# A change to a kernel

A Trainium2 kernel in raw Bass. Each change is traced through the code before it is run; then its result is given, and at the end why.

## The inputs

From the reference program:

~~~python
kernel_name = 'mk_conv_attn_hybrid_d4_conv_nchw1024_r4_a5df83'
~~~

The reference program's inputs, by name, type and shape:

~~~text
x: float32 [4, 256, 16, 16]
L0_conv_w1: float32 [64, 256, 1, 1]
L0_conv_gn1_scale: float32 [64]
L0_conv_gn1_bias: float32 [64]
L0_conv_w_off: float32 [27, 64, 3, 3]
L0_conv_b_off: float32 [27]
L0_conv_w2: float32 [64, 64, 3, 3]
L0_conv_gn2_scale: float32 [64]
L0_conv_gn2_bias: float32 [64]
L0_conv_w3: float32 [256, 64, 1, 1]
L0_conv_gn3_scale: float32 [256]
L0_conv_gn3_bias: float32 [256]
L1_conv_in_proj_w: float32 [768, 256]
L1_conv_in_proj_b: float32 [768]
L1_conv_dw_w: float32 [256, 1, 3]
L1_conv_dw_b: float32 [256]
L1_conv_dbc_w: float32 [34, 256]
L1_conv_dbc_b: float32 [34]
L1_conv_A_log: float32 [2, 8]
L1_conv_Dparam: float32 [2]
L1_conv_mobius: float32 [2, 4]
L1_conv_out_proj_w: float32 [256, 256]
L1_conv_out_proj_b: float32 [256]
L2_attn_w_qkv: float32 [256, 768]
L2_attn_w_proj: float32 [256, 256]
L2_attn_b_proj: float32 [256]
L2_ffn_gate_w: float32 [8, 256]
L2_ffn_w1: float32 [8, 512, 256]
L2_ffn_w2: float32 [8, 256, 512]
L2_ffn_w3: float32 [8, 512, 256]
L3_attn_Wq: float32 [256, 256]
L3_attn_Wk: float32 [256, 256]
L3_attn_Wv: float32 [256, 256]
L3_attn_Wo: float32 [256, 256]
L3_attn_bo: float32 [256]
L3_ffn_Wg: float32 [256, 8]
L3_ffn_W1: float32 [8, 256, 1024]
L3_ffn_W2: float32 [8, 256, 1024]
L3_ffn_W3: float32 [8, 1024, 256]
~~~

## The kernel

This version passes the check below. Parts that the changes do not touch are left out, as marked.

~~~python
from contextlib import ExitStack
import numpy as np
import concourse.bass as bass
from concourse import mybir
F32 = mybir.dt.float32
BF16 = mybir.dt.bfloat16
I32 = mybir.dt.int32
U32 = mybir.dt.uint32
ACT = mybir.ActivationFunctionType
ALU = mybir.AluOpType
AX_X = mybir.AxisListType.X
P = 128
B, C, HW = 4, 256, 16
# ... lines 14 to 20 left out
S = 8
# ... lines 22 to 24 left out
HALF = P // 2
MAXBLK = ((2 * TOK + E * (HALF - 1)) // HALF + 1) // 2
BANK = 512
class GroupNorm:
    def __init__(self, name, sb, sem, parts, cols, eps):
# ... lines 30 to 32 left out
        self.square = sb(f"{name}_square", [parts, cols])
# ... lines 34 to 46 left out
    def partition_moments(self, dve):
# ... lines 48 to 52 left out
        dve.tensor_tensor(self.square[:], self.moments[:, :, 0], self.moments[:, :, 0],
                          ALU.mult).then_inc(self.s_moments, 1)
        dve.wait_ge(self.s_moments, 2)
        dve.tensor_tensor(self.moments[:, :, 1], self.moments[:, :, 1], self.square[:],
# ... lines 57 to 61 left out
    def variance(self, dve, psum):
# ... lines 63 to 65 left out
        dve.tensor_tensor(self.square[:], self.group[:, :, 0], self.group[:, :, 0],
                          ALU.mult).then_inc(self.s_var, 1)
        dve.wait_ge(self.s_var, 2)
        dve.scalar_tensor_tensor(self.var[:], self.group[:, :, 1], self.eps, self.square[:],
# ... lines 70 to 107 left out
        self.before = take(NT, N)
# ... lines 109 to 184 left out
def deformable_conv(nc, sem, sbuf, psum, k):
    with ExitStack() as ctx:
# ... lines 187 to 250 left out
        def _(sp):
# ... lines 252 to 254 left out
            for dst, src in ((pair, k.dram["pair"]), (gn64, k.dram["gn64"]), (w_off, k.dram["w_off"]), (b_off, k.dram["b_off"]),
                             (grid, k.dram["grid"]), (iota, k.dram["iota"]), (w2, k.dram["w2"]), (k.ident_sb, k.dram["ident"]),
# ... lines 257 to 272 left out
        def _(dve):
# ... lines 274 to 349 left out
            xs = x[:].rearrange("p t b n -> p (t b) n")
            for i in range(CT * B):
                dve.scalar_tensor_tensor(pre[:, i, :], psum[:, i // 2, (i % 2) * N:(i % 2) * N + N],
                                         g3.scale[:, i:i + 1], xs[:, i, :], ALU.mult, ALU.add).then_inc(s_pre, 1)
# ... lines 354 to 418 left out
        def _(pe):
# ... lines 420 to 460 left out
            for b in range(B):
                for j in range(BANKS):
# ... lines 463 to 470 left out
                    for a in range(GROUP):
                        s, tap = (GROUP * j + a) // TAPS, (GROUP * j + a) % TAPS
                        for t in range(NT):
                            last = pe.transpose(psum[:, J % 4, a * N + P * t:a * N + P * t + P],
                                                weights[:, b % 2, t, tap, P * s:P * s + P], k.ident_sb[:])
# ... lines 476 to 489 left out
def selective_scan(nc, sem, sbuf, psum, k):
# ... lines 491 to 493 left out
    with ExitStack() as ctx:
# ... lines 495 to 506 left out
        xs = sb("xs", [P, CT, B, N + 2])
# ... lines 508 to 572 left out
        PAIRS = HEADS * B // 2
# ... lines 574 to 587 left out
        def _(pool):
            pool.memset(xs[:, :, :, 0:1], 0.0).then_inc(s_zero, 1)
            pool.memset(xs[:, :, :, N + 1:N + 2], 0.0).then_inc(s_zero, 1)
# ... lines 591 to 606 left out
        def _(dve):
# ... lines 608 to 611 left out
            for t in range(CT):
                dve.wait_ge(s_silu, t + 1)
                dve.wait_ge(s_zero, 2)
                dve.tensor_scalar(conv[:, t], xs[:, t, :, 0:N], dw[:, t, 0:1], dw[:, t, 3:4], ALU.mult, ALU.add).then_inc(s_cv, 1)
                dve.wait_ge(s_cv, 3 * t + 1)
                dve.scalar_tensor_tensor(conv[:, t], xs[:, t, :, 1:N + 1], dw[:, t, 1:2], conv[:, t],
                                         ALU.mult, ALU.add).then_inc(s_cv, 1)
                dve.wait_ge(s_cv, 3 * t + 2)
                dve.scalar_tensor_tensor(conv[:, t], xs[:, t, :, 2:N + 2], dw[:, t, 2:3], conv[:, t],
# ... lines 621 to 721 left out
        def _(act):
            act.wait_ge(s_w_in, 16 * 3)
            act.activation(warm[:], b_in[:], ACT.Silu)
            def silu_in(i):
                act.wait_ge(s_in, i + 1)
                source = psum[:, BANKS_IN[i]:BANKS_IN[i] + 2, :].rearrange("p a n -> p (a n)")
                if i < CT:
                    target = xs[:, i, :, 1:N + 1]
# ... lines 730 to 783 left out
        def _(pe):
            for h in range(HEADS):
                for r in range(NT):
                    for t in range(NT):
                        last = pe.transpose(psum[:, 4 + h, N * r + P * t:N * r + P * t + P],
                                            order[:, h, t, P * r:P * r + P], k.ident_sb[:])
# ... lines 790 to 811 left out
            for i in range(TT // 2):
                for a in range(2):
                    for t in range(CT):
                        last = pe.transpose(psum[:, i, C * a + P * t:C * a + P * t + P],
                                            xf[:, t, P * (2 * i + a):P * (2 * i + a) + P], k.ident_sb[:])
# ... lines 817 to 842 left out
            def sum_states(i):
# ... lines 844 to 847 left out
                pe.matmul(psum[:, 6 + pair % 2, :], k.ident_sb[:], prod[:, i % DEEP, :],
                          start=(s == 0), stop=(s == S - 1)).then_inc(s_acc, 1)
            def spread(i, row, bank, done):
                h, half = i // S // 2, i // S % 2
                pe.matmul(psum[:, bank + i % 2, :], select[:, row * S + i % S, :],
# ... lines 853 to 872 left out
            for i in range(TT // 2):
                for a in range(2):
                    for t in range(CT):
                        last = pe.transpose(psum[:, i, C * a + P * t:C * a + P * t + P],
                                            k.x1[:, t].rearrange("p b n -> p (b n)")[:, P * (2 * i + a):P * (2 * i + a) + P],
                                            k.ident_sb[:])
                last.then_inc(s_x1t, 1)
            pe.wait_ge(s_ys, PAIRS)
            for i in range(TT // 2):
                pe.wait_ge(s_x1o, i + 1)
                for a in range(2):
                    for h in range(HEADS):
                        last = pe.transpose(psum[:, i, C * a + P * h:C * a + P * h + P],
                                            y_scan[:, h, P * (2 * i + a):P * (2 * i + a) + P], k.ident_sb[:])
# ... lines 887 to 944 left out
def square_identity(pe, k, bank, times):
    for _ in range(times):
        pe.matmul(bank[:, 0:P], k.ident_sb[:], k.ident_sb[:], start=True, stop=True)
# ... lines 948 to 971 left out
def attention(nc, sem, sbuf, psum, k, w, causal, tag, prefetch):
    with ExitStack() as ctx:
# ... lines 974 to 1222 left out
        def _(pe):
            def turn_image(i):
                pe.wait_ge(ln.s_out, 2 * i + 2)
                for t in range(CT):
                    for a in range(2):
                        last = pe.transpose(psum[:, 4 + i, N * t + P * a:N * t + P * a + P],
                                            normed[:, 2 * i + a, P * t:P * t + P], k.ident_sb[:])
# ... lines 1230 to 1283 left out
            def turn_maxima(g, taken):
# ... lines 1285 to 1287 left out
                for t in range(NT):
                    last = pe.transpose(psum[0:GROUP, 0, P * t:P * t + P], maxima[:, g, t, :], k.ident_sb[:])
# ... lines 1290 to 1325 left out
            def turn_contexts(g):
                pe.wait_ge(s_raw, g + 1)
                for a in range(NT):
                    for j in range(NT):
                        last = pe.transpose(psum[:, 6 + g % 2, N * a + P * j:N * a + P * j + P],
                                            raw[:, g % 2, N * j + P * a:N * j + P * a + P], k.ident_sb[:])
                last.then_inc(s_ct, 1)
            def turn_back(g):
                pe.wait_ge(s_div, g + 1)
                for a in range(NT):
                    last = pe.transpose(psum[:, 6 + g % 2, P * a:P * a + P], ctx_t[:, g % 2, a, :], k.ident_sb[:])
# ... lines 1337 to 1377 left out
CHUNK = 512
CHUNK_COLS = 2 * CT * CHUNK + CHUNK // P * C
RING_CHUNKS = 6
PAIRED = (MAXBLK + 1) // 2 * 2
HALVES = TOK // HALF
# ... lines 1383 to 1388 left out
def experts_ffn(nc, sem, sbuf, psum, k, w, chunks, s_loaded, tag, finish=None):
    RING_EXPERTS = RING_CHUNKS // chunks
    with ExitStack() as ctx:
# ... lines 1392 to 1399 left out
        earlier = sb("earlier", [P, 2, P], BF16)
# ... lines 1401 to 1439 left out
        xs = sb("xs", [P, 2, C])
        x_t = sb("x_t", [P, 2, CT, P])
        silu = sb("silu", [P, 2, CHUNK])
        gated = sb("gated", [P, 2, CHUNK])
# ... lines 1444 to 1470 left out
        s_g = sm("gated")
# ... lines 1472 to 1481 left out
        X_BANK, Y_BANK, G_BANK = 7, 6, 4
        block = ctx.enter_context(nc.Block())
        PAIRS = MAXBLK // 2 - 1
# ... lines 1485 to 1512 left out
        def _(pool):
# ... lines 1514 to 1521 left out
            def load_x(j, odd, turned=None):
# ... lines 1523 to 1527 left out
                pool.indirect_dma_start(out=xs[:, odd, :], out_offset=None, in_=k.rows_in,
# ... lines 1529 to 1553 left out
        def _(dve):
# ... lines 1555 to 1593 left out
            step(dve.tensor_scalar(base[:], base[:], float(HALF), None, ALU.mult))
# ... lines 1595 to 1634 left out
            def gate(q, b):
                dve.wait_ge(s_up, 2 * q + 2)
                dve.wait_ge(s_si, q + 1)
                dve.tensor_tensor(gated[:, b, :], silu[:, b, :], psum[:, 2 * b + 1, :], ALU.mult).then_inc(s_g, 1)
            def take_x(j, b):
                dve.wait_ge(s_xt, j + 1)
                dve.tensor_copy(x_t[:, b].rearrange("p t n -> p (t n)"), psum[:, X_BANK, 0:C]).then_inc(s_xto, 1)
            def copy_down(j, c, b):
                at = dve.value_load(table[0:1, 0, bass.ds(j, 1), 1:2], min_val=0, max_val=(RING_EXPERTS - 1) * chunks * CHUNK_COLS)
# ... lines 1644 to 1649 left out
                dve.tensor_copy(w_down[:, b, :], k.ring[:, bass.ds(at + start, CHUNK // P * C)]).then_inc(s_wd, 1)
# ... lines 1651 to 1696 left out
        def _(act):
# ... lines 1698 to 1704 left out
            act.activation(silu[:, 0, 0:1], k.ident_sb[:, 0:1], ACT.Silu)
# ... lines 1706 to 1708 left out
            def take_gated(q, b):
                act.wait_ge(s_gt, q + 1)
                act.activation(gated_t[:, b, :], psum[:, G_BANK + b, :], ACT.Copy).then_inc(s_gto, 1)
            def second_expert(j):
                act.wait_ge(s_table, 1)
                loads = act.value_load(table[0:1, 1, bass.ds(j, 1), 1:2], min_val=16, max_val=16 * E)
                at = act.value_load(table[0:1, 0, bass.ds(j, 1), 1:2], min_val=0,
                                    max_val=(RING_EXPERTS - 1) * chunks * CHUNK_COLS)
                return loads, at
            def copy_up(second, c, side, b):
                loads, at = second
# ... lines 1720 to 1723 left out
                act.activation(w_up[:, b, CT * CHUNK * side:CT * CHUNK * (side + 1)],
                               k.ring[:, bass.ds(at + start, CT * CHUNK)], ACT.Copy).then_inc(s_wu, 1)
            second = second_expert(0)
            for side in range(2):
                copy_up(second, 0, side, 0)
            if chunks == 1:
                second = second_expert(1)
            copy_up(second, chunks - 1, 0, 1)
            silu_of(0, 0)
            copy_up(second, chunks - 1, 1, 1)
            if chunks == 2:
                take_gated(0, 0)
                second = second_expert(1)
                copy_up(second, 0, 0, 0)
                silu_of(1, 1)
                copy_up(second, 0, 1, 0)
            def block_step(i, odd, more=True):
                j = 2 * i + (1 if odd else 2)
                if chunks == 2:
                    second = second_expert(j)
                    take_gated(2 * j - 1, 1)
                    copy_up(second, 1, 0, 1)
                    silu_of(2 * j, 0)
                    copy_up(second, 1, 1, 1)
                    take_gated(2 * j, 0)
                    if more:
                        second = second_expert(j + 1)
                        copy_up(second, 0, 0, 0)
                    silu_of(2 * j + 1, 1)
                    if more:
                        copy_up(second, 0, 1, 0)
                else:
                    take_gated(j - 1, 1 - odd)
                    if more:
                        second = second_expert(j + 1)
                        copy_up(second, 0, 0, 1 - odd)
                    silu_of(j, odd)
                    if more:
                        copy_up(second, 0, 1, 1 - odd)
            block_step(0, 1)
            block_step(0, 0)
            with act.Fori(1, PAIRS) as i:
                block_step(i, 1)
                block_step(i, 0)
            block_step(PAIRS, 1, more=False)
            take_gated(chunks * MAXBLK - 1, 1)
            if finish is not None:
                for i in range(TT // 2):
                    act.wait_ge(s_ft, i + 1)
                    act.activation(k.x1[:, :, i, :], psum[:, i, :].rearrange("p (t n) -> p t n", t=CT), ACT.Copy).then_inc(s_fo, 1)
        @block.tensor
        def _(pe):
            square_identity(pe, k, psum[:, 7, :], 9)
            for i in range(TT // 2):
                if i:
                    square_identity(pe, k, psum[:, 7, :], 3)
                pe.wait_ge(ln.s_out, 2 * i + 2)
                for t in range(CT):
                    for a in range(2):
                        last = pe.transpose(psum[:, i, N * t + P * a:N * t + P * a + P],
                                            normed[:, 2 * i + a, P * t:P * t + P], k.ident_sb[:])
                last.then_inc(s_ht, 1)
            pe.wait_ge(s_w, 16 * 9)
            pe.wait_ge(s_hto, TT // 2)
            for T in range(TT):
                for t in range(CT):
                    last = pe.matmul(psum[:, 4, E * T:E * T + E], h_t[:, t, P * T:P * T + P], gate_w[:, t, :],
                                     start=(t == 0), stop=(t == CT - 1))
            last.then_inc(s_lg, 1)
            pe.wait_ge(s_r, 8)
            ranks = psum[:, 5, 0:TT * E]
            pe.matmul(ranks, earlier[:, 0, :], either[:].rearrange("p t e -> p (t e)"), start=True, stop=False)
            for T in range(TT - 1):
                pe.matmul(ranks[:, E * (T + 1):].rearrange("p (t e) -> p t e", e=E), earlier[:, 1, :],
                          either[:, T:T + 1, :].broadcast_to([P, TT - 1 - T, E]), start=False, stop=(T == TT - 2))
            for T in range(TT):
                last = pe.matmul(psum[:, 6, 0:E], earlier[:, 1, :], either[:, T, :], start=(T == 0), stop=(T == TT - 1))
            last.then_inc(s_rank, 1)
            for c in range(2):
                pe.wait_ge(s_hot, c + 1)
                pe.wait_ge(s_lab, 2 * (c + 1))
                for T in range(TT):
                    last = pe.matmul(psum[:, 7, 0:2 * PAIRED], row_hot[:, c, T, :], label_hot[:, c, T].rearrange("p l b -> p (l b)"),
# ... lines 1807 to 1818 stand in the diff
                    pe.wait_ge(s_wu, 2 * q + side + 1)
                    for t in range(CT):
                        start = CHUNK * (CT * side + t)
                        pe.matmul(psum[0:HALF, 2 * b + side, :], x_t[:, xb, t, 0:HALF],
                                  k.ring[:, bass.ds(at + (CHUNK_COLS * c + start), CHUNK)], start=(t == 0), stop=(t == CT - 1))
                        last = pe.matmul(psum[HALF:P, 2 * b + side, :], x_t[:, xb, t, HALF:P],
                                         w_up[:, b, start:start + CHUNK], start=(t == 0), stop=(t == CT - 1))
                    last.then_inc(s_up, 1)
# ... lines 1827 to 1833 stand in the diff
                pe.wait_ge(s_wd, q + 1)
                for a in range(CHUNK // P):
                    start, stop = c == 0 and a == 0, c == chunks - 1 and a == CHUNK // P - 1
                    column = CHUNK_COLS * c + 2 * CT * CHUNK + C * a
                    pe.matmul(psum[0:HALF, Y_BANK, 0:C], gated_t[:, b, P * a:P * a + HALF],
                              k.ring[:, bass.ds(at + column, C)], start=start, stop=stop)
                    last = pe.matmul(psum[HALF:P, Y_BANK, 0:C], gated_t[:, b, P * a + HALF:P * a + P],
                                     w_down[:, b, C * a:C * a + C], start=start, stop=stop)
                last.then_inc(s_dn[c], 2)
            def ring_column(j):
                return pe.value_load(table[0:1, 0, bass.ds(j, 1), 0:1], min_val=0,
                                     max_val=(RING_EXPERTS - 1) * chunks * CHUNK_COLS)
            pe.wait_ge(s_slot, 1)
            square_identity(pe, k, psum[:, 6, :], 12)
            at = ring_column(0)
            turn_x(0, 0, 16)
            pe.wait_ge(s_xto, 1)
            up(0, 0, 0, at, 0)
            if chunks == 2:
                turn_gated(0, 0)
            turn_x(1, 1, 16)
            if chunks == 2:
                up(1, 0, 1, at, 1)
                down(0, 0, at, 0)
            def block_step(i, odd, at_before, more=True):
                j = 2 * i + (1 if odd else 2)
                at = ring_column(j)
                for c in range(chunks):
                    b = c if chunks == 2 else odd
                    q = chunks * j + c
                    turn_gated(q - 1, 1 - b)
                    if c == chunks - 1 and more:
                        turn_x(j + 1, 1 - odd, 16 * (i + 2))
                    if c == 0:
                        pe.wait_ge(s_xto, j + 1)
                    up(q, odd, b, at, c)
                    if c == chunks - 1:
                        before = j if chunks == 2 else j - 1
                        if above_zero(before):
                            pe.wait_ge(s_y, before)
                    if c == 0:
                        down(q - 1, 1 - b, at_before, chunks - 1)
                    else:
                        down(q - 1, 1 - b, at, c - 1)
                return at
            def turn(i):
                block_step(i, 0, block_step(i, 1, ring_column(2 * i)))
            turn(0)
            with pe.Fori(1, PAIRS) as i:
                turn(i)
            at = block_step(PAIRS, 1, ring_column(2 * PAIRS), more=False)
            turn_gated(chunks * MAXBLK - 1, 1)
            pe.wait_ge(s_y, MAXBLK - 1)
            down(chunks * MAXBLK - 1, 1, at, chunks - 1)
            if finish is not None:
                for i in range(TT // 2):
                    pe.wait_ge(s_t, 4 * (i + 1))
                    for t in range(CT):
                        for a in range(2):
                            last = pe.transpose(psum[:, i, N * t + P * a:N * t + P * a + P],
                                                k.t[:, 2 * i + a, P * t:P * t + P], k.ident_sb[:])
                    last.then_inc(s_ft, 1)
class Shared:
    pass
def _host_arrays(inputs):
    bf16 = mybir.dt.np(BF16)
    f = {n: np.asarray(a) for n, a in inputs.items()}
    a = {}
    def tiles(m, rows=P):
        return np.ascontiguousarray(m.reshape((m.shape[0] // rows, rows) + m.shape[1:]).swapaxes(0, 1))
    def per_image(v):
        return np.repeat(v[..., None], B, axis=-1)
    a["x"] = np.ascontiguousarray(f["x"].reshape(B, CT, P, N).transpose(2, 1, 0, 3))
    a["w1"] = np.tile(tiles(f["L0_conv_w1"].reshape(CB, C).T), (1, 1, 2))
    w_off = f["L0_conv_w_off"].reshape(27, CB, 3, 3).transpose(2, 1, 3, 0)
    a["w_off"] = np.stack([np.concatenate([w_off[0], w_off[1]]), np.concatenate([w_off[2], np.zeros_like(w_off[2])])], 1)
    a["b_off"] = np.tile(f["L0_conv_b_off"].reshape(1, 27), (P, 1))
    w2 = f["L0_conv_w2"].reshape(CB, CB, TAPS).transpose(1, 2, 0).reshape(CB, TAPS * CB)
    a["w2"] = np.concatenate([w2, np.zeros_like(w2)])
    w3 = f["L0_conv_w3"].reshape(C, CB).T
# ... lines 1914 to 1973 left out
    a["steps"] = np.tile(np.arange(0, TOK, HALF, dtype=np.float32), (P, 1))
# ... lines 1975 to 1979 left out
def build(nc, k, out):
    with ExitStack() as ctx:
# ... lines 1982 to 1985 left out
        psum = ctx.enter_context(nc.psum_tensor("psum", [P, 8, BANK], F32))
        k.ident_sb = sb("ident_sb", [P, P])
# ... lines 1988 to 2042 left out
~~~

## The check

Each version is built for the chip and then run in the instruction-level simulator with its race detector on. The run must end, and the outputs must be finite and agree with the reference within bounds. A version can fail by a data race, a semaphore race, a deadlock, NaN or inf, wrong values, a read of memory that it has not written, or a refusal by the build. The simulator fills memory that was never written with NaN and refuses most reads of bytes that still belong to an earlier tile. The race detector takes semaphore waits and drains, with what follows from them, as order. Queue order serves between TensorE's matmuls and transposes, except in the row-tile case below; on another engine it does not order a compute instruction's write after an earlier compute instruction's read, whatever the distance. It also counts as data races, when nothing orders them, two engines on one PSUM bank and 32-partition quadrant, reads included; two matmuls from different row tiles of one tiling mode into one bank and quadrant; and two Pool instructions in which different Q7 cores both read or both write the same 16 partitions, the cores being counted from each operand's start partition. A wait on an engine's compute instruction covers its earlier compute instructions. Most reads of SBUF or PSUM bytes last written under another tensor's name are refused, padding included.

## Change 1, to the kernel above

~~~diff
--- before.py
+++ after.py
@@ -1807,12 +1807,18 @@
                                      start=(c == 0 and T == 0), stop=(c == 1 and T == TT - 1))
             last.then_inc(s_turn, 1)
             pe.wait_ge(s_table, 1)
+            def turn_square(out, square):
+                for at in (0, HALF):
+                    for row in (0, HALF):
+                        last = pe.matmul(out[at:at + HALF, row:row + HALF], square[row:row + HALF, at:at + HALF],
+                                         k.ident_sb[row:row + HALF, row:row + HALF], start=True, stop=True)
+                return last
             def turn_x(j, b, loads):
                 pe.wait_ge(s_x[b], loads)
                 if above_zero(j):
                     pe.wait_ge(s_xto, j)
                 for t in range(CT):
-                    last = pe.transpose(psum[:, X_BANK, P * t:P * t + P], xs[:, b, P * t:P * t + P], k.ident_sb[:])
+                    last = turn_square(psum[:, X_BANK, P * t:P * t + P], xs[:, b, P * t:P * t + P])
                 last.then_inc(s_xt, 1)
             def up(q, xb, b, at, c):
                 for side in range(2):
@@ -1827,7 +1833,7 @@
             def turn_gated(q, b):
                 pe.wait_ge(s_g, q + 1)
                 for a in range(CHUNK // P):
-                    last = pe.transpose(psum[:, G_BANK + b, P * a:P * a + P], gated[:, b, P * a:P * a + P], k.ident_sb[:])
+                    last = turn_square(psum[:, G_BANK + b, P * a:P * a + P], gated[:, b, P * a:P * a + P])
                 last.then_inc(s_gt, 1)
             def down(q, b, at, c):
                 pe.wait_ge(s_gto, q + 1)
~~~

### Trace

1. The diff, hunk by hunk.
 - Hunk 1a adds `turn_square(out, square)`: four `pe.matmul` calls, each with `start=True, stop=True`, over `at` and `row` in (0, 64).
 - Hunk 1b makes `turn_x` call it on `psum[:, X_BANK, ...]` (bank 7) and `xs[:, b, ...]`, twice (t = 0, 1). `last.then_inc(s_xt, 1)` stays.
 - Hunk 2 makes `turn_gated` call it on `psum[:, G_BANK + b, ...]` (banks 4 and 5) and `gated[:, b, ...]`, four times. `last.then_inc(s_gt, 1)` stays.
 - No semaphore, buffer or space changes.

2. Values. Is the result still the transpose? The Trainium skill's TensorE page gives `lhsT.T @ rhs`. For `at` = 64, `row` = 0 the stationary operand is `square[0:64, 64:128]` and the moving operand `k.ident_sb[0:64, 0:64]`. The output `out[64+i, 0+j]` is then square[j, 64+i]. For `row` = 64 the identity block `k.ident_sb[64:128, 64:128]` is the diagonal one, so it is a true identity. The four blocks (0,0), (0,64), (64,0) and (64,64) cover all 128 × 128 outputs once. This closes on `out[at:at + HALF, row:row + HALF]`.

3. Operand legality. Each stationary and moving pair starts on the same partition (0 or 64), and the output starts on partition 0 or 64; all are SBUF inputs with a PSUM output. `xs`, `gated` and `k.ident_sb` are declared without BF16, unlike `earlier`, so the operands of one matmul match in dtype. The widths are 64 columns, inside one bank. Nothing here calls for a refusal.

4. Written bits. Does each `start=True` lose an earlier block? It clears bits, not data, and every block is written once without accumulation. For `at` = 0 the second matmul clears the bits over bank 7, quadrants 0 and 1, while columns 0:64 keep their data. This closes on `start=True, stop=True`, one matmul per block.

5. Cross-engine order in `turn_x`. For j = 0 the call `turn_x(0, 0, 16)` waits `s_x[0]` at 16, and the `xs` bytes come from `pool.indirect_dma_start(out=xs[:, odd, :]`. For j = 1 and later `pe.wait_ge(s_xto, j)` puts the writes after DVE's `dve.tensor_copy(x_t[:, b]..., psum[:, X_BANK, 0:C])` of block j − 1. For `turn_gated` the wait `s_g >= q + 1` covers the producing `gated` write. The reader of the result waits `s_xt >= j + 1` or `s_gt >= q + 1`, raised by the last matmul only; the TensorE page says matmuls complete in program order. The reads by other engines are as well guarded as before.

6. TensorE against itself. What row tiles do the four matmuls use? Each contracts over K = 64. With `row` = 0 the operands lie on partitions 0:64, so the row tile is at row 0; with `row` = 64 they lie on 64:128, so it is at row 64. M = 64 in both, so the tiling mode is one and the same, 64 × 64.
 The order for t = 0 in bank 7 is:
 - (at 0, row 0): partitions 0:64, columns 0:64.
 - (at 0, row 64): partitions 0:64, columns 64:128.
 - (at 64, row 0): partitions 64:128, columns 0:64.
 - (at 64, row 64): partitions 64:128, columns 64:128.
 The first two share bank 7 and quadrants 0 and 1 and come from different row tiles. The last two do so on quadrants 2 and 3.

7. Does anything order the first two? Between them there is no wait: the loop body holds only `pe.matmul`, and the only increment is after the last one. Queue order serves TensorE except across row tiles, which is this case. Disjoint columns do not help: the Trainium skill's PSUM page says different row tiles may not access one bank at the same time, and reports the collision error or silently wrong sums for two such writes into one bank × quadrant. The check counts exactly this pair. The suspicion stands.

8. Comparison with the split matmuls in `up`: `x_t[:, xb, t, 0:HALF]` and `x_t[:, xb, t, HALF:P]` use all 128 partitions for contraction, so they are column tiles with one row tile, and they write different quadrants. They set no precedent for the new form.

9. The remaining place. `turn_gated` repeats the pattern four times per call in bank 4 or 5, with the same unordered pairs; for a = 0, b = 0 the first pair is in bank 4, partitions 0:64.

10. Weighing. Values, legality and semaphore counts close. The row-tile conflict is present on every schedule, first at `turn_x(0, 0, 16)` between `row` = 0 and `row` = 64 with `at` = 0 in bank 7. The forecast is a data race on a PSUM bank, reported before any output is compared.

Verdict before the run: it fails with a data race (chance of passing: 5 in 100).

### Result

The version failed with a data race.

~~~text
PsumBankConflict: PSUM bank conflict (core 0): PE WRITE(psum) and the earlier PE WRITE(psum) both use PSUM bank 7, partitions 0-31, and nothing orders them: the earlier instruction is PE instruction #1208 and engine PE is only synchronized with PE instructions through #1195. PSUM collision: two Tensor Engine matmuls from different row tiles (stationary operands at SBUF partitions 0 and 64, tiling mode 64x64) write the same PSUM bank quadrant (partitions 0-63 and 0-63) without ordering. The PE array runs different row tiles of one tiling mode concurrently; on trn2 this is NRT error 1004 (PSUM_COLLISION) at 4 or more fp32 columns per matmul and silently wrong sums at 1-2 columns.
Prior Instruction I-4435 :  PE Matmult wait:S[f2_x_loaded_even]>=16 out=[dt.float32@psum_set+3584:[[4096, 64], [1, 64]]] in=[dt.float32@ident_sb_set:[[128, 64], [1, 64]], dt.float32@f2_xs_set:[[512, 64], [1, 64]]] start_tensor_calc=True stop_tensor_calc=True tile_size=(64, 64) tile_position=(0, 0) 
Current Instruction I-4436 :  PE Matmult out=[dt.float32@psum_set+3648:[[4096, 64], [1, 64]]] in=[dt.float32@ident_sb_set+8256:[[128, 64], [1, 64]], dt.float32@f2_xs_set+32768:[[512, 64], [1, 64]]] start_tensor_calc=True stop_tensor_calc=True tile_size=(64, 64) tile_position=(64, 0) 
~~~

## Trying a fix

Steps 6 and 7 found this fault. I-4435, at `tile_position=(0, 0)`, and I-4436, at `(64, 0)`, are `turn_x(0, 0, 16)`'s `row` 0 and 64 blocks with `at` 0, in bank 7. The fix tried here drops the `row` slices on the contraction; mending `turn_square` also mends `turn_gated`.

~~~diff
--- before.py
+++ after.py
@@ -1810,7 +1810,6 @@
             def turn_square(out, square):
                 for at in (0, HALF):
-                    for row in (0, HALF):
-                        last = pe.matmul(out[at:at + HALF, row:row + HALF], square[row:row + HALF, at:at + HALF],
-                                         k.ident_sb[row:row + HALF, row:row + HALF], start=True, stop=True)
+                    last = pe.matmul(out[at:at + HALF, :], square[:, at:at + HALF],
+                                     k.ident_sb[:], start=True, stop=True)
                 return last
             def turn_x(j, b, loads):
~~~

Both matmuls of a square now contract over all 128 partitions, so they share one row tile and write different quadrants, as in `up`. Each gives `square[j, at + i]` at `out[at + i, j]`, so every element is still written once. Semaphore counts and space are unchanged. The remaining risk is a plain matmul's arithmetic in place of `pe.transpose`: a NaN or inf in `xs` or `gated` would spread over 128 rows instead of 64. Nothing printed suggests one. Chance of passing: 90 in 100.

The patched version passed the check.

The pass confirms that the two column-tile matmuls per square are ordered well enough in `turn_x` and `turn_gated`, and that the values stay within bounds; the patched version was not run on a chip. The 128 rows named for a NaN or inf are rows of the source square: in `out` they are the 128 columns of one row, where change 1 would have reached 64. The patch cures the fault and adds no wait. It gives up the 64-row split of the contraction, and so the concurrent row tiles, but keeps the split by `at`. No other printed place slices the contraction this way.

## Why change 1 failed

The deciding rule stands in the stated check and on the Trainium skill's PSUM page: two row tiles of one tiling mode may not write one bank and quadrant unordered, and TensorE queue order does not serve there. Before the change each `pe.transpose` contracted over all 128 partitions, so one row tile made every write and queue order was enough.

A chip would be harmed: the PSUM page reports error 1004 for such writes at 4 or more fp32 columns, and these have 64.

The trace in hindsight. The forecast was right, and steps 6 and 7 decided it. Step 3 took the dtypes from declarations that omit BF16, a default not printed; the message shows float32 for `xs` and the identity. Step 9's conflict in banks 4 and 5 was not run, since the check stopped at bank 7; the repaired `turn_square` serves that call too, so the patched version does not have it.

To carry over. When matmuls contract over fewer than 128 partitions, as the pieces of this split do, check whether two of one tiling mode that lie in different row tiles (here stationary operands starting at partitions 0 and 64) write the same PSUM bank and quadrant with nothing that orders them; disjoint columns and TensorE queue order do not make that safe.
